# A change to a kernel

A Trainium2 kernel in raw Bass. Each change is traced through the code before it is run; then its result is given, and at the end why.

## The inputs

From the reference program:

~~~python
kernel_name = 'mk_hybrid_d2_jaxref_r8_86de9d'
~~~

The reference program's inputs, by name, type and shape:

~~~text
L0_attn_a_input_tensor: float32 [1, 2048, 128]
L0_attn_a_in_proj_w: float32 [512, 128]
L0_attn_a_conv_w: float32 [256, 4]
L0_attn_a_conv_b: float32 [256]
L0_attn_a_x_proj_w: float32 [40, 256]
L0_attn_a_dt_proj_w: float32 [256, 8]
L0_attn_a_dt_proj_b: float32 [256]
L0_attn_a_A_log: float32 [256, 16]
L0_attn_a_D: float32 [256]
L0_attn_a_out_proj_w: float32 [128, 256]
L0_attn_a_norm_w: float32 [128]
L0_attn_a_ffn_w1: float32 [512, 128]
L0_attn_a_ffn_b1: float32 [512]
L0_attn_a_ffn_w2: float32 [128, 512]
L0_attn_a_ffn_b2: float32 [128]
L0_attn_a_ffn_norm_w: float32 [128]
L0_attn_b_g_ln: float32 [128]
L0_attn_b_Wq: float32 [128, 128]
L0_attn_b_Wkv: float32 [128, 256]
L0_attn_b_Wo: float32 [128, 128]
L0_ffn_Wg: float32 [8, 128]
L0_ffn_W1: float32 [8, 256, 128]
L0_ffn_b1: float32 [8, 256]
L0_ffn_W2: float32 [8, 256, 128]
L0_ffn_b2: float32 [8, 256]
L0_ffn_W3: float32 [8, 128, 256]
L0_ffn_b3: float32 [8, 128]
L1_attn_a_W_in: float32 [128, 512]
L1_attn_a_conv_w: float32 [256, 4]
L1_attn_a_conv_b: float32 [256]
L1_attn_a_W_x: float32 [256, 40]
L1_attn_a_W_dt: float32 [8, 256]
L1_attn_a_b_dt: float32 [256]
L1_attn_a_A_log: float32 [256, 16]
L1_attn_a_D: float32 [256]
L1_attn_a_W_out: float32 [256, 128]
L1_attn_b_w_in: float32 [384, 128]
L1_attn_b_w_out: float32 [128, 128]
L1_ffn_qweights: int32 [6, 128, 128]
L1_ffn_scales: float32 [6, 128, 8]
L1_ffn_biases: float32 [6, 128]
L1_ffn_lora_a: float32 [6, 32, 128]
L1_ffn_lora_b: float32 [6, 128, 32]
L1_ffn_ln_gamma: float32 [3, 128]
L1_ffn_ln_beta: float32 [3, 128]
~~~

## The kernel

This version passes the check below. Parts that the changes do not touch are left out, as marked.

~~~python
from contextlib import ExitStack, contextmanager
import concourse.bass as bass
import numpy as np
from concourse import mybir
F32 = mybir.dt.float32
BF16 = mybir.dt.bfloat16
I32 = mybir.dt.int32
ALU = mybir.AluOpType
ACT = mybir.ActivationFunctionType
AX = mybir.AxisListType
ds = bass.ds
P = 128
TOK = 2048
NT = TOK // P
CH = 512
NC = TOK // CH
TPC = CH // P
D_IN = 256
NH2 = D_IN // P
NS = 16
# ... lines 21 to 23 left out
SPL = 3
SCT = 1024
NSC = TOK // SCT
FF = 512
NF = FF // P
NE = 8
EF = 256
NEF = EF // P
HEADS = 16
# ... lines 33 to 38 stand in the diff
SB = P // HEADS
class Memory:
    count = 0
    def __init__(self, nc, ctx, tag):
        self.nc, self.ctx, self.tag = nc, ctx, tag
# ... lines 44 to 46 left out
    def sb(self, n, shape, dt=F32):
        return self.ctx.enter_context(self.nc.sbuf_tensor(self.name(n), list(shape), dt))
    def ps(self, n, shape, dt=F32):
        return self.ctx.enter_context(self.nc.psum_tensor(self.name(n), list(shape), dt))
    def sem(self, n):
        return self.nc.alloc_semaphore(self.name(n))
@contextmanager
def fresh_semaphores(nc):
    before = nc.snapshot_sems()
# ... lines 56 to 60 left out
def chunk(c):
    return slice(c * CH, (c + 1) * CH)
class Weights(dict):
    pass
def group(m, dram, tag, names):
# ... lines 66 to 69 left out
    for n in names:
        src = dram[f"{tag}_{n}"]
# ... lines 72 to 75 left out
    for dst, src, sem in loads:
        eng.dma_start(dst[tuple(slice(None) for _ in dst.shape)], src).then_inc(sem, 16)
class LayerNorm:
    def __init__(self, m, g, x, xn, xT=None, turned=None, rounds=1, w=None, first=0, last=NC):
        self.g, self.x, self.xn, self.xT, self.turned, self.rounds, self.w = g, x, xn, xT, turned, rounds, w
        self.first, self.last = first, last
# ... lines 82 to 89 left out
    def at(self, c, r):
        return self.rounds * (c - self.first) + r
    def here(self, c):
        return self.first <= c < self.last
# ... lines 94 to 101 left out
    def moments(self, dve, c, r=0):
# ... lines 103 to 110 left out
        dve.tensor_scalar(self.var_eps[:, tiles], self.mean_var[:, tiles, 1], 1e-5, None, ALU.add).then_inc(self.var_ready, 1)
# ... lines 112 to 137 left out
    def copy(self, act, c):
# ... lines 139 to 141 left out
        act.activation(self.xT[:, chunk(c)], self.turned[:, c % 2, :], ACT.Identity,
                       scale=1.0 if self.w is None else self.w["gain"][:, 0:1]).then_inc(self.copied, 1)
def mamba(nc, g, w, tag, x, xn, finish, normed, loads=()):
    with ExitStack() as ctx:
        m = Memory(nc, ctx, tag)
        gate = m.sb("gate", [P, NH2, TOK])
        u = m.sb("u", [P, NH2, TOK])
        with ExitStack() as inner:
            mi = Memory(nc, inner, tag)
            delta = mi.sb("delta", [P, NH2, TOK])
            du = mi.sb("du", [P, NH2, TOK])
            bc3 = mi.sb("bc3", [SPL * 2 * NS, TOK], BF16)
            bc_dram = nc.dram_tensor(tag + "_bc_rows", (2 * NS, TOK), F32, kind="Internal").ap()
# ... lines 155 to 159 left out
def mamba_inputs(nc, g, w, tag, x, xn, u, gate, delta, du, bc3, bc_dram, neg_a, diag_d, normed, loads):
    with ExitStack() as ctx:
# ... lines 162 to 207 left out
        def _(pe):
            pe.wait_ge(w.loaded, w.full)
            for k, (what, c, h) in enumerate(items):
# ... lines 211 to 215 left out
                    if what == "u" or what == "gate":
# ... lines 217 to 219 left out
                        pe.matmul(bank(what, c, h), wt, xT[:, chunk(c)], start=True, stop=True).then_inc(made, 1)
# ... lines 221 to 231 left out
        def _(act):
# ... lines 233 to 242 left out
            for s in range(NC + 2):
                if 2 <= s < NC + 2:
                    c = s - 2
                    for h in range(NH2):
                        act.wait_ge(conv, tap(c, CONV - 2, h))
                        act.activation(u[:, h, chunk(c)], u[:, h, chunk(c)], ACT.Silu).then_inc(u_ready, 1)
# ... lines 249 to 260 left out
                if 2 <= s < NC + 2:
                    c = s - 2
                    act.wait_ge(made, product_made("xd", c))
                    act.activation(xd[:, chunk(c)], bank("xd", c)[0:XDBL, :], ACT.Copy).then_inc(xd_ready, 1)
                    act.wait_ge(xd_ready, c + 1)
                    if c >= 2:
                        act.wait_ge(stacked[c % 2], 16 * SPL * (c // 2))
                    act.activation(parts[:, 0, c % 2, :], xd[:, chunk(c)], ACT.Copy).then_inc(split_0, 1)
                if 1 <= s <= NC:
                    c = s - 1
                    for h in range(NH2):
                        act.wait_ge(made, product_made("gate", c, h))
                        act.activation(gate[:, h, chunk(c)], bank("gate", c, h), ACT.Silu).then_inc(gate_ready, 1)
# ... lines 274 to 278 left out
        def _(dve):
# ... lines 280 to 286 left out
            for s in range(NC + 1):
# ... lines 288 to 298 left out
                if 1 <= s <= NC:
# ... lines 300 to 303 left out
                    for k in range(CONV - 1):
                        for h in range(NH2):
                            if k:
                                dve.wait_ge(conv, tap(c, k - 1, h))
                            dve.scalar_tensor_tensor(u[:, h, chunk(c)], raw[:, h, k + c * CH:k + (c + 1) * CH],
                                                     w["conv_w"][:, h, k:k + 1], u[:, h, chunk(c)],
                                                     ALU.mult, ALU.add).then_inc(conv, 1)
            for c in range(NC):
                dve.wait_ge(delta_ready, NH2 * (c + 1))
                dve.tensor_tensor(du[:, :, chunk(c)], delta[:, :, chunk(c)], u[:, :, chunk(c)], ALU.mult).then_inc(du_ready, 1)
        @block.gpsimd
        def _(pool):
            norm.power(pool, 0)
            for s in range(STEPS):
# ... lines 318 to 324 left out
                if 2 <= s < NC + 2:
# ... lines 326 to 329 left out
                    pool.tensor_tensor(rest[:, c % 2, :], xd[:, chunk(c)], parts[:, 0, c % 2, :], ALU.subtract).then_inc(rest_ready, 1)
        @block.sync
        def _(sp):
            start_loads(sp, loads)
            for c in range(NC):
                sp.wait_ge(xd_ready, c + 1)
                sp.dma_start(bc_dram[:, chunk(c)], xd[RANK:XDBL, chunk(c)]).then_inc(c_stored, 16)
# ... lines 337 to 341 left out
            for s in range(2):
                sp.wait_ge(stacked[s], 16 * SPL * NC // 2)
            sp.wait_ge(g.late.loaded, g.late.full)
def mamba_scan(nc, g, tag, u, delta, du, bc3, bc_dram, neg_a, diag_d, gate):
    with ExitStack() as ctx:
# ... lines 347 to 352 left out
        part = [m.sb(f"part{s}", [P, CH]) for s in range(2)]
# ... lines 354 to 368 left out
        cleared = m.sem("cleared")
# ... lines 370 to 373 left out
        def time(q, first=0, last=SCT):
# ... lines 375 to 378 left out
        def _(pe):
            def rows(q):
# ... lines 381 to 409 left out
        def _(act):
            for q in range(STEPS):
# ... lines 412 to 419 left out
                act.activation(drive[:, 1, MADE[1]:SCT], part[q % 2][:, :], ACT.Copy).then_inc(part_placed, 1)
        @block.vector
        def _(dve):
            dve.memset(carry[:, :, :], 0.0).then_inc(cleared, 1)
            dve.wait_ge(cleared, 1)
            def step(q):
# ... lines 426 to 429 left out
                for h in range(NH2):
# ... lines 431 to 438 left out
                    dve.tensor_tensor_scan(state[half(q, h)][:, :], decay[half(q, h)][:, :], drive[:, h, :],
                                           carry[:, h, q % NS:q % NS + 1], ALU.mult, ALU.add).then_inc(scanned, 1)
# ... lines 441 to 481 left out
def mamba_out_add(nc, g, w, tag, x, xn, gated, raw, eff_all, bias3):
    with ExitStack() as ctx:
# ... lines 484 to 498 left out
        def _(sp):
            sp.wait_ge(parts_ready, SPL)
            for s in range(SPL):
                sp.dma_start(bias3[s:s + 1, :, :], parts[:, s, :]).then_inc(stacked, 16)
            sp.wait_ge(stacked, 16 * SPL)
# ... lines 504 to 517 left out
        def _(dve):
# ... lines 519 to 537 left out
            for c in range(NC):
                dve.wait_ge(summed, c + 1)
                xc = x[:, TPC * c:TPC * (c + 1), :]
                dve.tensor_tensor(xc, acc[:, c, :].rearrange("p (j f) -> p j f", f=P), xc, ALU.add).then_inc(added, 1)
# ... lines 542 to 549 left out
def mamba_out_ffn(nc, g, w_out, w, tag, x, xn, gated):
    with ExitStack() as ctx:
# ... lines 552 to 644 left out
        def _(dve):
# ... lines 646 to 651 left out
            def rms_of_r():
                link(dve.tensor_tensor(sq[:, :, :], r[:, :, :], r[:, :, :], ALU.mult))
                link(dve.tensor_reduce(ms[:, :], sq[:, :, :], AX.X, ALU.add))
                dve.tensor_scalar(ms[:, :], ms[:, :], 1.0 / P, 1e-12, ALU.mult, ALU.add).then_inc(ms_ready, 1)
                norms[0] += 1
                dve.wait_ge(rms_ready, norms[0])
            def first(c):
                dve.wait_ge(o_ready, c + 1)
                dve.tensor_tensor(r[:, :, :], pso[:, :].rearrange("p (j f) -> p j f", f=P),
                                  xn[:, TPC * c:TPC * (c + 1), :], ALU.add).then_inc(o_read, 1)
# ... lines 662 to 667 left out
            def second(c):
                dve.wait_ge(f2_ready, c + 1)
                dve.tensor_tensor(r[:, :, :], ps2[:, :].rearrange("p (j f) -> p j f", f=P),
                                  hm[:, TPC * c:TPC * (c + 1), :], ALU.add).then_inc(f2_read, 1)
# ... lines 672 to 677 left out
                dve.tensor_tensor(xc, r[:, :, :], xc, ALU.add).then_inc(added, 1)
# ... lines 679 to 689 left out
def moe(nc, g, w, tag, x, xn, next_rounds):
    with ExitStack() as ctx:
# ... lines 692 to 701 left out
        oT = m.sb("oT", [P, CH])
# ... lines 703 to 725 left out
        exp_done = m.sem("exp_done")
# ... lines 727 to 746 left out
        def _(pe):
# ... lines 748 to 750 left out
            def product(c, e):
                for f in range(NEF):
# ... lines 753 to 756 left out
                    pe.matmul(pso[:, :], w["w3_T"][:, e, f, :], hid[:, k % SL, :], start=k == 0,
                              stop=k == K - 1, skip_group_check=True).then_inc(hid_free, 1)
            def add_b3(c):
                pe.matmul(pso[:, :], w["b3"][:, :], comb_T[:, tokens(c)], start=False, stop=False,
                          skip_group_check=True)
# ... lines 762 to 818 left out
        def _(act):
# ... lines 820 to 826 left out
            def tail(c, more):
# ... lines 828 to 831 left out
                act.activation(oT[:, :], pso[:, :], ACT.Copy).then_inc(o_free, 1)
# ... lines 833 to 837 left out
            for k in range(K):
# ... lines 839 to 841 left out
                if k == 6:
                    act.wait_ge(gap_ready, 1)
                    act.activation(e_gap[:, :, :], gap[:, :, :], ACT.Exp).then_inc(exp_done, 1)
                if k in (11, 13):
                    for c in range(k - 11, k - 9):
                        act.wait_ge(comb_turned, c + 1)
                        act.activation(comb_T[:, chunk(c)], psp[:, c % 2, :], ACT.Copy).then_inc(comb_copied, 1)
# ... lines 849 to 852 left out
        def _(dve):
# ... lines 854 to 879 left out
            def softmax():
                dve.wait_ge(exp_done, 1)
# ... lines 882 to 884 left out
            def put_weights():
                link(dve.tensor_tensor(is0[:, :, :], is0[:, :, :], spread(weight0[:, :, :], NE), ALU.mult))
                link(dve.tensor_tensor(is1[:, :, :], is1[:, :, :], spread(weight1[:, :, :], NE), ALU.mult))
                dve.tensor_tensor(is0[:, :, :], is0[:, :, :], is1[:, :, :], ALU.add).then_inc(weights_ready, 1)
            def make_mid(c, k, slot):
# ... lines 890 to 892 left out
                dve.scalar_tensor_tensor(mid[:, slot, :], psv[:, f, :], w["b2"][:, e, f:f + 1], silu[:, k % SL, :],
                                         ALU.add, ALU.mult).then_inc(v_free, 1)
# ... lines 895 to 905 left out
            def tail(c, more):
# ... lines 907 to 911 left out
                dve.tensor_tensor(xc, pst[:, :], xc, ALU.add).then_inc(added, 1)
# ... lines 913 to 972 left out
        def _(sp):
            for c in range(NC):
                sp.wait_ge(comb_copied, c + 1)
                sp.dma_start(comb_dram[:, chunk(c)], comb_T[:, chunk(c)]).then_inc(comb_stored[c], 16)
            for c in range(NC):
                sp.wait_ge(comb_stored[c], 16)
                for e in range(NE):
# ... lines 980 to 982 left out
                    sp.dma_start(w_rows[:, n % WR, :], comb_dram[e:e + 1, chunk(c)].broadcast_to([P, CH])).then_inc(row_loaded[n % WR], 16)
def qlora_mlp(nc, g, w, tag, x, xn, more):
    with ExitStack() as ctx:
# ... lines 986 to 1018 left out
        def _(pe):
            def linear(n):
# ... lines 1021 to 1029 left out
                for j in range(TPC):
                    last = pe.matmul(psy[:, n % 2, tile(j)], hT[:, tile(TPC * c + j)], w["eff"][:, 2 * b, :],
                                     start=False, stop=True, skip_group_check=True)
# ... lines 1033 to 1064 left out
        def _(dve):
            def moments(n):
# ... lines 1067 to 1081 left out
                dve.tensor_scalar(var_eps[:, n % 2, :], mean_var[:, :, 1], 1e-5, None, ALU.add).then_inc(var_ready, 1)
            def residual(n):
                b, c = divmod(n, NC)
# ... lines 1085 to 1087 left out
                dve.scalar_tensor_tensor(hT[:, chunk(c)], psz[:, n % 2, :], w["bias_cols"][:, 2 * b + 1:2 * b + 2],
                                         hT[:, chunk(c)], ALU.add, ALU.add).then_inc(h_ready, 1)
# ... lines 1090 to 1101 left out
            for c in range(NC):
                dve.wait_ge(x_ready, c + 1)
                xc = x[:, TPC * c:TPC * (c + 1), :]
                dve.tensor_tensor(xc, psx[:, c % 2, :].rearrange("p (j f) -> p j f", f=P), xc, ALU.add).then_inc(added, 1)
# ... lines 1106 to 1147 left out
                if 1 <= n <= N:
                    normalise(n - 1)
def attention(nc, g, w, tag, dram, x, xn, alibi):
    with ExitStack() as ctx:
# ... lines 1152 to 1157 stand in the diff
        QB = 3
        LEAD = 14
        TURN = 5
        LAST = HEADS - 1
# ... lines 1162 to 1164 left out
        q_dram = nc.dram_tensor(tag + "_q_parts", (HEADS, SPL, DH, TOK), BF16, kind="Internal").ap()
        k_dram = nc.dram_tensor(tag + "_k_parts", (HEADS, DH, SPL, TOK), BF16, kind="Internal").ap()
        o_dram = nc.dram_tensor(tag + "_outputs", (HEADS, P, TOK), F32, kind="Internal").ap()
        v = m.sb("v", [P, NT, P])
        with ExitStack() as early:
            me = Memory(nc, early, tag + "pr")
            xT = me.sb("xT", [P, TOK])
            rest = [me.sb(n + "_rest", [P, 2, CH]) for n in ("q", "k")]
            parts = [me.sb(n, [P, SPL, NC, CH], BF16) for n in ("q_parts", "k_parts")]
        oT = m.sb("oT", [P, 4, TOK])
        sums = m.sb("sums", [HEADS * SB, NC, 4, JT])
        o_sb = m.sb("o_sb", [P, NC, CH])
        with ExitStack() as late:
            ml = Memory(nc, late, tag + "ou")
            total = ml.sb("total", [P, 2, CH])
# ... lines 1180 to 1187 stand in the diff
        neg_max = m.sb("neg_max", [P, NT])
        max_rest = m.sb("max_rest", [P, NT])
        max_parts = m.sb("max_parts", [P, 2, 32], BF16)
        zeros = m.sb("zeros", [SPL * 2 * NS, 32], BF16)
        max_T = m.sb("max_T", [SPL * NT, P], BF16)
        with ExitStack() as early:
            acc = Memory(nc, early, tag + "pr").ps("acc", [P, SPL, CH])
        ps_k = m.ps("ps_k", [P, KB, CH])
# ... lines 1196 to 1203 left out
        norm = LayerNorm(m, g, x, xn, xT, turned, rounds=rounds, w=None if alibi else w, first=NC - 1)
# ... lines 1205 to 1213 left out
        op_loaded = [m.sem(f"op_loaded{s}") for s in range(SLOT)]
        alibi_loaded = m.sem("alibi_loaded")
        max_loaded = [m.sem(f"max_loaded{s}") for s in range(SLOT)]
        ones_loaded = m.sem("ones_loaded")
# ... lines 1218 to 1221 left out
        max_set = m.sem("max_set")
        neg_ready = m.sem("neg_ready")
        max_ready = m.sem("max_ready")
        chain = m.sem("chain")
# ... lines 1226 to 1231 stand in the diff
        last_back = [m.sem(f"last_back{c}") for c in range(NC)]
        last_sums = [m.sem(f"last_sums{c}") for c in range(NC)]
        paired = m.sem("paired")
        summed = m.sem("summed")
        inverted = m.sem("inverted")
        spread_ready = m.sem("spread_ready")
        upper_ready = m.sem("upper_ready")
        lower_ready = m.sem("lower_ready")
        total_ready = m.sem("total_ready")
# ... lines 1241 to 1245 left out
        BACKS = 1 + NC
# ... lines 1247 to 1253 left out
        NK = len(k_items)
        ends = [max(i for i, item in enumerate(k_items) if item[0] == c) for c in range(NC)]
        begins = [0] + [e + 1 for e in ends[:-1]]
        assert NK == NQ and NK % 4 == 0
        POSITIONS = NQ * HEADS + TURN + 1
# ... lines 1259 to 1261 left out
        for p in range(POSITIONS):
            if turned_at(p) is not None:
                turn_use[turned_at(p)] = len(item_use) + len(turn_use)
            if p < NQ * HEADS:
                item_use[p] = len(item_use) + len(turn_use)
        USES = len(item_use) + len(turn_use)
        def stream(turn, item, first, last):
            for p in range(first, min(last, POSITIONS)):
                if turned_at(p) is not None:
                    turn(turned_at(p))
                if p < NQ * HEADS:
                    item(p // NQ, p % NQ)
        def pieces(n):
            c, j, first, width = k_items[n]
            if c and j == TPC * c:
                return [(0, 0, CH - P), (3, CH - P, CH)]
            return [(min(j - TPC * c, 2) if c and j > TPC * c else j % 4, first, first + width)]
        through = [sum(len(pieces(a)) for a in range(4 * (n // 4 + 1))) for n in range(NK)]
        PIECES = through[NK - 1]
        def move_sums(eng, c):
            for r in range(4):
                eng.dma_start(sums[LAST * SB:(LAST + 1) * SB, c, r, :],
# ... lines 1284 to 1286 left out
        def _(pe):
            def project(c):
                pe.wait_ge(norm.copied, c + 1)
                for o, wt in enumerate((w["wq"], w["wk"])):
                    if c:
                        pe.wait_ge(left[o], c)
                    pe.matmul(acc[:, o, :], wt[:, :], xT[:, chunk(c)], start=True, stop=True).then_inc(projected, 1)
# ... lines 1294 to 1301 left out
            def part(t, r):
                return slice(t * P + 32 * r, t * P + 32 * r + 32)
            def turn(h):
# ... lines 1305 to 1307 left out
                for r in range(2):
                    last = pe.matmul(ps_q[32 * r:32 * r + 32, use % QB, 0:P], max_parts[:, r, :], g["ident_b"][:, :],
                                     start=True, stop=True, skip_group_check=True)
                last.then_inc(q_ready, 1)
            def item(h, n):
                t, kc = q_items[n]
                use = item_use[NQ * h + n]
                width = min(CH, (t + 1) * P - kc * CH)
# ... lines 1316 to 1319 left out
                if n == 0 and h:
                    pe.wait_ge(op_loaded[h % SLOT], 16 * OPS * (h // SLOT + (h % SLOT > 0)))
                bank_free(use)
                for r in range(4):
                    last = pe.matmul(ps_q[32 * r:32 * r + 32, use % QB, 0:width], q_op[h % SLOT][0:NR, part(t, r)],
                                     k_op[h % SLOT][0:NR, kc * CH:kc * CH + width], start=True, stop=True,
                                     skip_group_check=True)
                last.then_inc(q_ready, 1)
            def scores(b):
                h, n = divmod(b, NK)
                c, j, first, width = k_items[n]
                if n == 0:
# ... lines 1332 to 1345 stand in the diff
                if n == 0:
                    pe.wait_ge(v_ready, h + 1)
# ... lines 1348 to 1353 stand in the diff
                    if c == 0 and j:
                        pe.matmul(ps_o[rows, 0, 0:first], zeros[:, :], g["sel"][:, 0:j, :], start=True, stop=True,
                                  skip_group_check=True)
                    pe.matmul(ps_o[rows, c % 2, lo:hi], vh[h % SLOT][:, j, :], probs[:, a % PSLOT, lo - first:hi - first],
                              start=j < 4, stop=j >= TPC * c, skip_group_check=True).then_inc(pv_done, 1)
            def spread(c):
# ... lines 1360 to 1362 left out
                for j in range(SB):
                    last = pe.matmul(ps_s[:, j * JT:(j + 1) * JT], g["sel_head"][:, j, :], inv[:, :], start=True, stop=True)
# ... lines 1365 to 1372 left out
            pe.wait_ge(w.loaded, w.full)
            norm.turn(pe, 0)
            for c in range(NC):
                if c + 1 < NC:
                    norm.turn(pe, c + 1)
# ... lines 1378 to 1384 stand in the diff
            for b in range(KB):
                scores(b)
            for h in range(HEADS):
                for n in range(0, NK, 4):
                    for a in range(n, n + 4):
                        b = NK * h + a
# ... lines 1391 to 1397 stand in the diff
                    if h == LAST and n == 28:
                        output(0)
                    if h == LAST and n == 32:
                        spread(1)
                    if h == LAST and n == 36:
# ... lines 1403 to 1407 left out
        def _(act):
# ... lines 1409 to 1412 left out
            def exps(b):
                h, n = divmod(b, NK)
                width = k_items[n][3]
                act.wait_ge(k_ready, b + 1)
                if b >= PSLOT:
                    act.wait_ge(pv_done, (h - (n < PSLOT)) * PIECES + through[n - PSLOT])
                act.activation(probs[:, n % PSLOT, 0:width], ps_k[:, b % KB, 0:width], ACT.Exp).then_inc(exp_done, 1)
            def output(h, c):
                act.wait_ge(pv_done, h * PIECES + through[ends[c]])
# ... lines 1422 to 1437 left out
            for h in range(HEADS):
                for n in range(NK):
                    if NK * h + n + AHEAD < NK * HEADS:
                        exps(NK * h + n + AHEAD)
                    if n in ends:
                        output(h, ends.index(n))
            act.wait_ge(o_read, NC * HEADS)
            move_sums(act, NC - 1)
        @block.vector
        def _(dve):
# ... lines 1448 to 1458 left out
            def turn(h):
                use = turn_use[h]
                dve.wait_ge(q_ready, use + 1)
                dve.tensor_copy(max_T[:, :], ps_q[0:SPL * NT, use % QB, 0:P]).then_inc(q_read, 1)
            def item(h, n):
                t, kc = q_items[n]
                use = item_use[NQ * h + n]
                width = min(CH, (t + 1) * P - kc * CH)
                dve.wait_ge(q_ready, use + 1)
                found, bank = maxes[:, t, kc:kc + 1], ps_q[:, use % QB, 0:width]
                if kc == t // TPC:
                    dve.tensor_tensor_reduce(bank, bank, g["mask_q"][:, CH - width:CH], 1.0, -3e38, ALU.add, ALU.max,
# ... lines 1471 to 1479 left out
            def invert(c):
                dve.wait_ge(last_sums[c], 16 * 4)
                dve.tensor_tensor(pair[:, :, :], sums[:, c, 0:2, :], sums[:, c, 2:4, :], ALU.add).then_inc(paired, 1)
# ... lines 1483 to 1485 left out
                dve.tensor_tensor(inv[:, :], pair[:, 0, :], pair[:, 1, :], ALU.add).then_inc(summed, 1)
                dve.wait_ge(summed, c + 1)
                dve.reciprocal(inv[:, :], inv[:, :]).then_inc(inverted, 1)
            def add_partials(c):
                s = c % 2
                dve.wait_ge(last_back[c], 16 * 4)
                if c >= 2:
                    dve.wait_ge(y_ready, c - 1)
                dve.tensor_tensor(total[:, s, :], oT[:, 0, chunk(c)], oT[:, 1, chunk(c)], ALU.add).then_inc(lower_ready, 1)
                dve.wait_ge(lower_ready, c + 1)
                dve.wait_ge(upper_ready, c + 1)
                dve.tensor_tensor(total[:, s, :], total[:, s, :], upper[:, s, :], ALU.add).then_inc(total_ready, 1)
            def divide(c):
                dve.wait_ge(total_ready, c + 1)
                dve.wait_ge(spread_ready, c + 1)
                dve.tensor_tensor(total[:, c % 2, :], total[:, c % 2, :], ps_s[:, :], ALU.mult).then_inc(normed, 1)
            def add(c):
                dve.wait_ge(y_ready, c + 1)
                xc = x[:, TPC * c:TPC * (c + 1), :]
                dve.tensor_tensor(xc, ps_y[:, c % 2, :].rearrange("p (j f) -> p j f", f=P), xc, ALU.add).then_inc(added, 1)
# ... lines 1506 to 1521 left out
            dve.wait_ge(k_ready, NK * LAST)
            dve.wait_ge(o_back, 16 * BACKS * LAST)
            for c in range(NC):
# ... lines 1525 to 1529 left out
                add(c)
# ... lines 1531 to 1534 left out
        def _(pool):
            def place(h):
                if h >= SLOT:
                    pool.wait_ge(pv_done, (h - SLOT + 1) * PIECES)
                pool.tensor_copy(vh[h % SLOT][:, :, 0:DH], v[:, :, h * DH:(h + 1) * DH]).then_inc(v_ready, 1)
            def split_maxima(h):
                def part(s):
                    return max_parts[:, :, :].rearrange("p r n -> p (r n)")[:, s * NT:(s + 1) * NT]
                pool.wait_ge(neg_ready, h + 1)
                pool.tensor_copy(part(0), neg_max[:, :]).then_inc(chain, 1)
                pool.wait_ge(chain, 3 * h + 1)
                pool.tensor_tensor(part(1), neg_max[:, :], part(0), ALU.subtract).then_inc(chain, 1)
# ... lines 1547 to 1552 stand in the diff
                pool.wait_ge(left[0], c + 1)
                pool.tensor_copy(parts[0][:, 1, c, :], rest[0][:, c % 2, :]).then_inc(second_part[0], 1)
                pool.wait_ge(second_part[0], c + 1)
                pool.tensor_tensor(parts[0][:, 2, c, :], rest[0][:, c % 2, :], parts[0][:, 1, c, :],
                                   ALU.subtract).then_inc(third_part[0], 1)
            for s in range(SLOT):
                pool.memset(vh[s][:, :, :], 0.0).then_inc(v_set, 1)
            pool.wait_ge(v_set, SLOT)
            for s in range(SLOT):
                pool.memset(vh[s][:, :, DH:DH + 1], 1.0).then_inc(v_set, 1)
            pool.wait_ge(v_set, 2 * SLOT)
# ... lines 1564 to 1580 stand in the diff
            def store_parts(c):
                for s, ready in enumerate((first_part, second_part, third_part)):
                    sp.wait_ge(ready[0], c + 1)
                    sp.dma_start(q_dram[:, s, :, chunk(c)], parts[0][:, s, c, :]).then_inc(stored[c], 16)
                for ready in (first_part, second_part, third_part):
                    sp.wait_ge(ready[1], c + 1)
                sp.dma_start(k_dram[:, :, :, chunk(c)].rearrange("h d s t -> (h d) s t"),
                             parts[1][:, :, c, :]).then_inc(stored[c], 16)
            def load_tokens(h, tokens, sem):
# ... lines 1590 to 1592 left out
                sp.dma_start(q_op[h % SLOT][0:PAIRS, tokens], q_rows.broadcast_to([SPL * DH, SPL, n])).then_inc(sem, 16)
                sp.dma_start(k_op[h % SLOT][0:PAIRS, tokens], k_rows.broadcast_to([SPL, SPL * DH, n])).then_inc(sem, 16)
            def load_alibi(h, sem):
                if alibi:
                    sp.dma_start(q_op[h % SLOT][PAIRS:NR, :], dram["alibi_q"][h:h + 1, :, :].rearrange("o r t -> (o r) t")).then_inc(sem, 16)
                    sp.dma_start(k_op[h % SLOT][PAIRS:NR, :], dram["alibi_k"][h:h + 1, :, :].rearrange("o r t -> (o r) t")).then_inc(sem, 16)
            def load(h):
                load_tokens(h, slice(0, TOK), op_loaded[h % SLOT])
                load_alibi(h, op_loaded[h % SLOT])
            def load_maxima(h):
                sp.wait_ge(q_read, turn_use[h] + 1)
                sp.dma_start(q_op[h % SLOT][NR:NR_MAX, :].rearrange("s (t p) -> s t p", p=P),
                             max_T[:, :]).then_inc(max_loaded[h % SLOT], 16)
            def store(h, c):
                sp.wait_ge(o_read, NC * h + c + 1)
                for r in range(4):
                    rows = slice(32 * r, 32 * r + DH + 1)
                    sp.dma_start(o_dram[h, rows, chunk(c)], o_sb[rows, c, :]).then_inc(o_stored[c], 16)
            def load_output(h):
                for c in range(NC):
                    sp.wait_ge(o_stored[c], (h + 1) * STORES)
                rows = o_dram[h, :, :].rearrange("(r d) t -> d r t", r=4)
                sp.dma_start(oT[h * DH:(h + 1) * DH, :, :], rows[0:DH, :, :]).then_inc(o_back, 16)
                for c in range(NC):
                    sp.dma_start(sums[h * SB:(h + 1) * SB, c, :, :],
                                 rows[DH, :, chunk(c)].rearrange("r (j t) -> j r t", j=SB)).then_inc(o_back, 16)
            def move_last(c):
                sp.wait_ge(o_read, NC * LAST + c + 1)
                if c < NC - 1:
                    move_sums(sp, c)
                for r in range(4):
# ... lines 1624 to 1630 stand in the diff
                load_tokens(0, chunk(c), head0_loaded[c])
            for c in range(NC):
                store_parts(c)
                if c:
                    load_first(c - 1)
            load_first(NC - 1)
            for h in range(1, SLOT):
                load(h)
            load_maxima(0)
            for h in range(HEADS):
                for c in range(NC):
                    if c == NC - 1:
                        if h + 1 < HEADS:
                            load_maxima(h + 1)
                        if 0 < h < LAST:
                            load_output(h - 1)
                        if h + SLOT < HEADS:
                            sp.wait_ge(k_ready, NK * (h + 1))
                            load(h + SLOT)
                    if h < LAST:
# ... lines 1651 to 1656 left out
MAMBA_FFN = ["w1_T", "b1", "w2_T", "b2_rows", "norm_w", "ffn_norm_w"]
QLORA = ["bias_cols", "gamma", "beta"]
QLORA_RAW = ["bias_0", "q_T", "scale_T", "lora_a", "lora_b_T"]
ATT0 = ["wq", "wk", "wv", "wo", "gain"]
# ... lines 1661 to 1667 stand in the diff
        m = Memory(nc, ctx, "all")
        x = m.sb("x", [P, NT, P])
        xn = m.sb("xn", [P, NT, P])
        x_loaded = m.sem("x_loaded")
        stored = m.sem("stored")
        g = group(m, dram, "c", CONST)
        g.late = group(m, dram, "c", CONST_LATE)
        g.update(g.late)
        g.norm = (m.sb("bn_stats", [P, NT, 6]), m.sb("mean_var", [P, NT, 2]), m.sb("var_eps", [P, NT]), m.sb("rstd", [P, NT]))
        m0 = group(m, dram, "m0", MAMBA)
        m0_ffn = group(m, dram, "m0", MAMBA_FFN)
        a0 = group(m, dram, "a0", ATT0)
        m1 = group(m, dram, "m1", MAMBA)
        ql = group(m, dram, "ql", QLORA)
        qr = group(m, dram, "qr", QLORA_RAW)
        a1 = group(m, dram, "a1", ATT1)
        me = group(m, dram, "me", MOE)
        ql["eff"] = m.sb("ql_eff", [P, QL, P])
        ql["bias3"] = m.sb("ql_bias3", [SPL, QL // 2, P], BF16)
        late = g.late.loads + m0_ffn.loads + me.loads + a0.loads + m1.loads + ql.loads + qr.loads + a1.loads
        with nc.Block() as block:
            @block.sync
            def _(sp):
                start_loads(sp, g.loads)
                for c in range(0, NC, 2):
                    sp.dma_start(x[:, TPC * c:TPC * (c + 1), :], dram["x"][:, TPC * c:TPC * (c + 1), :]).then_inc(x_loaded, 16)
# ... lines 1694 to 1697 left out
            def _(act):
                for c in range(1, NC, 2):
                    act.dma_start(x[:, TPC * c:TPC * (c + 1), :], dram["x"][:, TPC * c:TPC * (c + 1), :]).then_inc(x_loaded, 16)
        plan = [
            lambda: mamba(nc, g, m0, "m0", x, xn, lambda gated: mamba_out_ffn(nc, g, m0, m0_ffn, "m0o", x, xn, gated), 0, late),
            lambda: moe(nc, g, me, "e0", x, xn, 2),
            lambda: attention(nc, g, a0, "a0", dram, x, xn, False),
# ... lines 1705 to 1707 left out
            lambda: attention(nc, g, a1, "a1", dram, x, xn, True),
# ... lines 1709 to 1720 left out
def constants():
    bf = mybir.dt.np(BF16)
    k, q = np.arange(P)[:, None], np.arange(P)[None, :]
    sel = np.zeros((SPL, 2 * NS, NS, P), np.float32)
    for n in range(NS):
        sel[:, n, n] = 1
    sel_head = np.zeros((HEADS, SB, SB, HEADS, DH), np.float32)
# ... lines 1728 to 1733 stand in the diff
    qa, ka = np.zeros((HEADS, ALIBI, TOK), np.float32), np.zeros((HEADS, ALIBI, TOK), np.float32)
    rest = slopes.copy()
    for s in range(SPL):
        part = rest.astype(bf).astype(np.float32)
        rest = rest - part
        for r, p in enumerate((hi, lo)):
            row = 4 * s + 2 * r
            qa[:, row], ka[:, row] = part[:, None], p
            qa[:, row + 1], ka[:, row + 1] = p, -part[:, None]
    return {
        "c_ident": np.eye(P, dtype=np.float32),
        "c_ident_b": np.eye(P, dtype=np.float32).astype(bf),
        "c_ones_row": np.ones((1, P), np.float32),
        "c_ones_3": np.ones((SPL, P), np.float32).astype(bf),
        "c_sel": sel.reshape(SPL * 2 * NS, NS, P).astype(bf),
# ... lines 1749 to 1759 stand in the diff
        return a.reshape((a.shape[0] // P, P) + a.shape[1:]).swapaxes(0, 1)
    def rows(a):
        return np.broadcast_to(a, (P, P))
    r = {"x": i["L0_attn_a_input_tensor"][0].reshape(NT, P, P).swapaxes(0, 1)}
    a = {k[len("L0_attn_a_"):]: v for k, v in i.items() if k.startswith("L0_attn_a_")}
    r.update({
# ... lines 1766 to 1769 left out
        "m0_b2_rows": a["ffn_b2"][None], "m0_norm_w": rows(a["norm_w"]),
        "m0_ffn_norm_w": rows(a["ffn_norm_w"]),
# ... lines 1772 to 1790 left out
    r.update({
        "qr_q_T": a["qweights"].transpose(2, 0, 1),
        "qr_scale_T": np.repeat(a["scales"], P // a["scales"].shape[2], axis=2).transpose(2, 0, 1),
# ... lines 1794 to 1798 left out
def kernel(**inputs):
# ... lines 1800 to 1802 left out
    arrays, dram = {}, {}
    laid = layouts({k: np.asarray(v) for k, v in inputs.items()})
    for name, a in {**laid, **constants()}.items():
        a = np.ascontiguousarray(a)
        arrays[f"in_{name}"] = a
        dram[name] = nc.dram_tensor(f"in_{name}", a.shape, mybir.dt.from_np(a.dtype), kind="ExternalInput").ap()
    out = nc.dram_tensor("out_x", (P, NT, P), F32, kind="ExternalOutput").ap()
    build(nc, dram, out)
    r = run_bass_kernel_spmd(nc, [arrays], core_ids=[0])
    got = r.results[0]["out_x"].reshape(P, NT, P).swapaxes(0, 1).reshape(1, TOK, P)
    return np.ascontiguousarray(got)
~~~

## The check

Each version is built for the chip and then run in the instruction-level simulator with its race detector on. The run must end, and the outputs must be finite and agree with the reference within bounds. A version can fail by a data race, a semaphore race, a deadlock, NaN or inf, wrong values, a read of memory that it has not written, or a refusal by the build. The simulator fills memory that was never written with NaN and refuses most reads of bytes that still belong to an earlier tile.

## Change 1, to the kernel above

~~~diff
--- before.py
+++ after.py
@@ -33,6 +33,7 @@
 DH = P // HEADS
 PAIRS = SPL * SPL * DH
 ALIBI = 12
+STEP = 3
 NEG = -1e30
 QL = 6
 LORA = 32
@@ -1152,6 +1153,7 @@
         m = Memory(nc, ctx, tag)
         NR = PAIRS + (ALIBI if alibi else 0)
         NR_MAX = NR + SPL
+        NR_STEP = NR_MAX + STEP
         SLOT = 4
         PSLOT = 8
         KB = 3
@@ -1180,8 +1182,8 @@
             upper = ml.sb("upper", [P, 2, CH])
             pair = ml.sb("pair", [P, 2, JT])
             inv = ml.sb("inv", [P, JT])
-        q_op = [m.sb(f"q_op{s}", [NR_MAX, TOK], BF16) for s in range(SLOT)]
-        k_op = [m.sb(f"k_op{s}", [NR_MAX, TOK], BF16) for s in range(SLOT)]
+        q_op = [m.sb(f"q_op{s}", [NR_STEP, TOK], BF16) for s in range(SLOT)]
+        k_op = [m.sb(f"k_op{s}", [NR_STEP, TOK], BF16) for s in range(SLOT)]
         vh = [m.sb(f"vh{s}", [P, NT, 32]) for s in range(SLOT)]
         probs = m.sb("probs", [P, PSLOT, CH])
         maxes = m.sb("maxes", [P, NT, NC])
@@ -1226,6 +1228,7 @@
         k_ready = m.sem("k_ready")
         exp_done = m.sem("exp_done")
         pv_done = m.sem("pv_done")
+        cleared = m.sem("cleared")
         o_read = m.sem("o_read")
         o_stored = [m.sem(f"o_stored{c}") for c in range(NC)]
         o_back = m.sem("o_back")
@@ -1332,14 +1335,14 @@
                     pe.wait_ge(max_loaded[h % SLOT], 16 * (h // SLOT + 1))
                 if b >= KB:
                     pe.wait_ge(exp_done, b - KB + 1)
-                d = j - TPC * c
-                for r in range(4):
-                    last = pe.matmul(ps_k[32 * r:32 * r + 32, b % KB, 0:width], k_op[h % SLOT][:, part(j, r)],
-                                     q_op[h % SLOT][:, c * CH + first:c * CH + first + width], start=True, stop=d < 0,
-                                     skip_group_check=True)
-                for r in range(4 if d >= 0 else 0):
-                    last = pe.matmul(ps_k[32 * r:32 * r + 32, b % KB, 0:P], g["ident_b"][:, part(0, r)],
-                                     g["mask_k"][:, :], start=False, stop=True, skip_group_check=True)
+                stretches = [(NR_MAX, 0, width)]
+                if j >= TPC * c:
+                    stretches = [(NR_STEP, 0, P), (NR_MAX, P, width)]
+                for rows, lo, hi in stretches:
+                    for r in range(4 if lo < hi else 0):
+                        last = pe.matmul(ps_k[32 * r:32 * r + 32, b % KB, lo:hi], k_op[h % SLOT][0:rows, part(j, r)],
+                                         q_op[h % SLOT][0:rows, c * CH + first + lo:c * CH + first + hi],
+                                         start=True, stop=True, skip_group_check=True)
                 last.then_inc(k_ready, 1)
             def times_v(h, n):
                 c = k_items[n][0]
@@ -1348,6 +1351,8 @@
                 if n in begins and NC * h + c >= 2:
                     pe.wait_ge(o_read, NC * h + c - 1)
                 pe.wait_ge(exp_done, NK * h + n + 4)
+                if n + 3 in ends:
+                    pe.wait_ge(cleared, TPC * (NC * h + c + 1))
                 for a, (r, lo, hi) in [(a, piece) for a in range(n, n + 4) for piece in pieces(a)]:
                     j, first = k_items[a][1:3]
                     rows = slice(32 * r, 32 * r + 32)
@@ -1378,7 +1383,7 @@
                 project(c)
             pe.wait_ge(max_set, 3)
             stream(turn, item, 0, NQ + LEAD)
-            pe.wait_ge(ones_loaded, 16 * SLOT)
+            pe.wait_ge(ones_loaded, 2 * 16 * SLOT)
             pe.wait_ge(v_copied, NC)
             for o in range(2):
                 pe.wait_ge(left[o], NC)
@@ -1391,7 +1396,10 @@
                         if b + KB < NK * HEADS:
                             scores(b + KB)
                         stream(turn, item, NQ + LEAD + b, NQ + LEAD + b + 1)
-                    times_v(h, n)
+                        if a == n and b:
+                            times_v(*divmod(b - 4, NK))
+                    if h == LAST and n == NK - 4:
+                        times_v(h, n)
                     if h == LAST and n == 24:
                         pe.wait_ge(q_read, USES)
                         spread(0)
@@ -1547,6 +1555,16 @@
                 pool.tensor_tensor(max_rest[:, :], neg_max[:, :], part(0), ALU.subtract).then_inc(chain, 1)
                 pool.wait_ge(chain, 3 * h + 3)
                 pool.tensor_tensor(part(2), max_rest[:, :], part(1), ALU.subtract).then_inc(max_ready, 1)
+            def clear_later_keys(h, c):
+                for n in range(ends[c] - TPC + 1, ends[c] + 1):
+                    pool.wait_ge(exp_done, NK * h + n + 1)
+                    pool.affine_select(out=probs[:, n % PSLOT, 0:P], in_=probs[:, n % PSLOT, 0:P], pattern=[[1, P]],
+                                       compare_op=ALU.is_ge, fill=0.0, base=0, channel_multiplier=-1).then_inc(cleared, 1)
+            def add_upper(c):
+                pool.wait_ge(last_back[c], 16 * 4)
+                if c >= 2:
+                    pool.wait_ge(total_ready, c - 1)
+                pool.tensor_tensor(upper[:, c % 2, :], oT[:, 2, chunk(c)], oT[:, 3, chunk(c)], ALU.add).then_inc(upper_ready, 1)
             for r in range(rounds):
                 norm.power(pool, NC - 1, r)
             for c in range(NC):
@@ -1564,17 +1582,22 @@
             pool.wait_ge(v_copied, NC)
             pool.wait_ge(max_set, 3)
             place(0)
+            split_maxima(0)
+            place(1)
             for h in range(HEADS):
-                split_maxima(h)
-                if h + 1 < HEADS:
-                    place(h + 1)
-            pool.wait_ge(k_ready, NK * LAST)
-            pool.wait_ge(o_back, 16 * BACKS * LAST)
-            for c in range(NC):
-                pool.wait_ge(last_back[c], 16 * 4)
+                for c in range(NC):
+                    if c == 1 and h + 2 < HEADS:
+                        place(h + 2)
+                    if c == NC - 1 and h + 1 < HEADS:
+                        split_maxima(h + 1)
+                    if c == NC - 1 and h == LAST:
+                        pool.wait_ge(o_back, 16 * BACKS * LAST)
+                        add_upper(0)
+                        add_upper(1)
+                    clear_later_keys(h, c)
+            for c in range(NC):
                 if c >= 2:
-                    pool.wait_ge(total_ready, c - 1)
-                pool.tensor_tensor(upper[:, c % 2, :], oT[:, 2, chunk(c)], oT[:, 3, chunk(c)], ALU.add).then_inc(upper_ready, 1)
+                    add_upper(c)
                 ahead.power(pool, c)
         @block.sync
         def _(sp):
@@ -1624,7 +1647,8 @@
                     sp.dma_start(oT[LAST * DH:(LAST + 1) * DH, r, chunk(c)],
                                  o_sb[32 * r:32 * r + DH, c, :]).then_inc(last_back[c], 16)
             for s in range(SLOT):
-                sp.dma_start(k_op[s][NR:NR_MAX, :], dram["ones_b"]).then_inc(ones_loaded, 16)
+                sp.dma_start(k_op[s][NR:NR_STEP, :], dram["ones_steps"]).then_inc(ones_loaded, 16)
+                sp.dma_start(q_op[s][NR_MAX:NR_STEP, :], dram["steps"]).then_inc(ones_loaded, 16)
             load_alibi(0, alibi_loaded)
             def load_first(c):
                 sp.wait_ge(stored[c], 64)
@@ -1661,7 +1685,7 @@
 ATT1 = ["wq", "wk", "wv", "wo"]
 MOE = ["b1", "w1_T", "b2", "w2_T", "g_T", "w3_T", "b3"]
 CONST = ["ident", "minus_half"]
-CONST_LATE = ["ident_b", "ones_row", "ones_3", "sel", "iota", "mask_q", "mask_k", "sel_head"]
+CONST_LATE = ["ident_b", "ones_row", "ones_3", "sel", "iota", "mask_q", "sel_head"]
 def build(nc, dram, out):
     Memory.count = 0
     with ExitStack() as ctx:
@@ -1728,6 +1752,7 @@
     for h in range(HEADS):
         for b in range(SB):
             sel_head[h, b, b, h] = 1
+    later = np.arange(TOK)[None, :] % P // 32 >= np.arange(1, STEP + 1)[:, None]
     slopes = (2.0 ** (-8.0 / HEADS * (np.arange(HEADS, dtype=np.float32) + 1.0))).astype(np.float32)
     pos = np.arange(TOK)
     hi, lo = (pos // P * P).astype(np.float32), (pos % P).astype(np.float32)
@@ -1749,11 +1774,11 @@
         "c_iota": np.tile(np.arange(NE, 0, -1, dtype=np.float32), (P, 1)),
         "c_minus_half": np.full((P, NT), -0.5, np.float32),
         "c_mask_q": np.where(np.arange(CH)[None, :] - (CH - P) > k, NEG, 0.0).astype(np.float32),
-        "c_mask_k": np.where(k > q, NEG, 0.0).astype(bf),
         "c_sel_head": sel_head.reshape(P, SB, P),
         "alibi_q": qa.astype(bf),
         "alibi_k": ka.astype(bf),
-        "ones_b": np.ones((SPL, TOK), np.float32).astype(bf),
+        "ones_steps": np.concatenate([np.ones((SPL, TOK), np.float32), later.astype(np.float32)]).astype(bf),
+        "steps": np.where(later, 0.0, NEG).astype(bf),
     }
 def layouts(i):
     def halves(a):
~~~

### Trace

1. The hunks, in order.
 - `STEP = 3` and `NR_STEP = NR_MAX + STEP` are new, and `q_op`/`k_op` get NR_STEP partitions.
 - A semaphore `cleared` is added.
 - `scores` drops the `mask_k` matmuls and issues stretches with 0:NR_STEP or 0:NR_MAX rows into `ps_k`.
 - `times_v` waits on `cleared`, the `ones_loaded` wait doubles, and `times_v` runs one group later.
 - Pool gets `clear_later_keys` (in place on `probs`) and `add_upper`; its head loop is reordered and its wait `k_ready, NK * LAST` goes.
 - SP loads `ones_steps` and `steps`. `mask_k` and `ones_b` leave the constants.

2. Shapes. DH=8, so PAIRS=72. Without alibi NR=72, NR_MAX=75, NR_STEP=78; with it 84, 87, 90, all at most 128. `ones_steps` is 3+3 rows for `k_op[s][NR:NR_STEP]`, and `steps` is 3 rows for `q_op[s][NR_MAX:NR_STEP]`. Both names are in `constants()`, whose entries become `dram` entries. The free size stays 4096 B a partition, and `mask_k` frees 256 B.

3. Who writes the new rows, and does anything overwrite them? `load_tokens` writes 0:PAIRS, `load_alibi` PAIRS:NR, `load_maxima` NR:NR_MAX. Rows NR_MAX:NR_STEP are written only by the new DMAs. There are 8 of them at 16 each, 128 in all, equal to `2 * 16 * SLOT`. PE waits for that full total before the first `scores`. `item` reads 0:NR only.

4. Mask arithmetic. Key row s is 1 where the key's 32-block is at least s+1; query row s is NEG where the query's block is below s+1. The product adds NEG (key block − query block) times when the key block is later, otherwise 0. The lowest value is about -3e30, finite, and Exp gives 0. The same 32×32 block stays unmasked. `affine_select` keeps where index − partition >= 0, that is query >= key, and fills 0.0 elsewhere. A future key inside a block could raise Exp above 1, since the maximum is causal. The alibi contribution is at most about 0.71·31=22, far from fp32 overflow, and the fill replaces the value. Content-score sizes depend on weights that are not shown; overflow would need a gap above 88.

5. PSUM in `scores`. For j = 4c, stretches are [0,128) and [128,512); for j = 4c+3 the width is 128, so the second runs no matmul and `last` is the first stretch's. The second `start=True` clears bits in the same bank and quadrant. The Trainium skill's PSUM page says such a clear leaves data alone; each stretch is a complete single-matmul group, so nothing accumulates afterwards. Contraction of 75 to 90 rows puts all in one row tile, and the four r values are column tiles in different quadrants. `last` is the final matmul in order, and the tensor engine page states matmuls complete in program order.

6. Item numbering. `k_items` is in lines left out; NK = 4+8+12+16 = 40 with j ascending fits `start=j < 4, stop=j >= TPC * c`. Then `ends` = 3, 11, 23, 39, diagonal items being the last four of each chunk, with groups n = 0, 8, 20, 36. The `cleared` target TPC·(4h+c+1) gives 4 for (0,0), 16 for (0,3) and 256 for (15,3). Pool clears in just that order, four increments each.

7. Is `probs` ordered between three engines? ACT writes and increments `exp_done`; Pool waits for `NK * h + n + 1`; PE waits for `cleared`; ACT rewrites slot n%8 only after `pv_done` covers n−8. The slot agrees across heads since 40 is a multiple of 8. The columns 0:P are the diagonal block, since `first` starts there. The chain holds.

8. Can the later `times_v` deadlock? At b = 40h+n, `scores(b+3)` needs exp b, which needs the PV group starting b−8, issued at the preceding group's first trip. Then `times_v(b-4)` needs exp count b. At b+4, exp b+4 needs the group b−4, already issued. For b=0 the call is skipped; at b=40 it is `times_v(0,36)`; group (15,36) runs after its inner loop, so all 160 groups run once. ACT at end e blocks in `output` until PV of e; PE reaches that after `scores(e+4)`, needing exp e+1. ACT has done exps through e+AHEAD, which suffices for AHEAD >= 1. AHEAD itself is in a line left out; its name and use imply a positive lead.

9. Pool order against maxima. `split_maxima(h+1)` follows clear (h,2), which needs exp count 40h+24. It needs the items of head h+1, streamed by b = 40h+25 (40+14+b = 40(h+2)−1). `times_v(20)` at b=24 needs only clear (h,2), already ahead in Pool. No PV before 40(h+1) needs clear (h,3). `turn(h+1)`, taken at TURN=5, comes near b=40h+31. No cycle follows. `place(h+2)` at c=1 waits for PV of heads through h−2, long finished, and precedes head h+2's use.

10. What did the removed `k_ready` wait protect? `total` and `upper` are in `late`, released before `q_op`, so they may overlay `q_op[0]` and `q_op[1]` (4096 B each). Head 15 uses slot 3. The early write of `upper` now comes after clear (15,2), which waited for `exp_done` 624; those Exps followed `k_ready`, later in PE order than every read of slots 0 to 2. The DMAs into them were awaited by PE. The lost order is thus implied by a stronger one.

11. Does `add_upper(0)` and `add_upper(1)` before clear (15,3) stall? `last_back[0]` and `[1]` follow outputs (15,0) and (15,1), which need no clear of chunk 3. Head 14's `load_output` is in lines left out. However DVE waits `o_back` 16·5·15 before its final loop, and PE's `output(0)` at n=28 sits before the last PV groups, so that count arrives before those groups. `add_upper(2)` needs `total_ready` 1, supplied after `upper_ready` 1; `times_v(15,36)` precedes the n=36 block. Increments of `upper_ready` remain in c order.

12. Legality. `affine_select` runs on Pool over SBUF `probs`, 128 partitions by 128 fp32, in place, pattern [[1,128]] matching the shape. No PSUM operand goes to Pool. `mask_k` and `ones_b` have no other printed reader.

13. Weighing. The riskiest new access is Pool's in-place clear of `probs` between ACT and PE. It is closed by `pe.wait_ge(cleared, TPC * (NC * h + c + 1))` and ACT's `pv_done` wait. Residual doubt lies in AHEAD, item order and the last head's hidden lines. The forecast is a pass.

Verdict before the run: it passes the check (chance of passing: 86 in 100).

### Result

The version passed the check. It also gave the right result on a Trainium2 chip.

## Why change 1 passed

A near version produced NaN or inf:

~~~text
NonfiniteError: dt.float32@a1_ps_k_587_set:[[1536, 128], [1, 512]]_acted has 14 nonfinite elements, 0.0213623046875%
~~~

From that version to this one (the hunks that bear on the fault; one other is left out):

~~~diff
--- before.py
+++ after.py
@@ -34,4 +34,5 @@
 PAIRS = SPL * SPL * DH
 ALIBI = 12
+STEP = 3
 NEG = -1e30
 QL = 6
@@ -1153,4 +1154,5 @@
         NR = PAIRS + (ALIBI if alibi else 0)
         NR_MAX = NR + SPL
+        NR_STEP = NR_MAX + STEP
         SLOT = 4
         PSLOT = 8
@@ -1181,6 +1183,6 @@
             pair = ml.sb("pair", [P, 2, JT])
             inv = ml.sb("inv", [P, JT])
-        q_op = [m.sb(f"q_op{s}", [NR_MAX, TOK], BF16) for s in range(SLOT)]
-        k_op = [m.sb(f"k_op{s}", [NR_MAX, TOK], BF16) for s in range(SLOT)]
+        q_op = [m.sb(f"q_op{s}", [NR_STEP, TOK], BF16) for s in range(SLOT)]
+        k_op = [m.sb(f"k_op{s}", [NR_STEP, TOK], BF16) for s in range(SLOT)]
         vh = [m.sb(f"vh{s}", [P, NT, 32]) for s in range(SLOT)]
         probs = m.sb("probs", [P, PSLOT, CH])
@@ -1334,8 +1336,12 @@
                 if b >= KB:
                     pe.wait_ge(exp_done, b - KB + 1)
-                for r in range(4):
-                    last = pe.matmul(ps_k[32 * r:32 * r + 32, b % KB, 0:width], k_op[h % SLOT][:, part(j, r)],
-                                     q_op[h % SLOT][:, c * CH + first:c * CH + first + width], start=True, stop=True,
-                                     skip_group_check=True)
+                stretches = [(NR_MAX, 0, width)]
+                if j >= TPC * c:
+                    stretches = [(NR_STEP, 0, P), (NR_MAX, P, width)]
+                for rows, lo, hi in stretches:
+                    for r in range(4 if lo < hi else 0):
+                        last = pe.matmul(ps_k[32 * r:32 * r + 32, b % KB, lo:hi], k_op[h % SLOT][0:rows, part(j, r)],
+                                         q_op[h % SLOT][0:rows, c * CH + first + lo:c * CH + first + hi],
+                                         start=True, stop=True, skip_group_check=True)
                 last.then_inc(k_ready, 1)
             def times_v(h, n):
@@ -1642,5 +1648,6 @@
                                  o_sb[32 * r:32 * r + DH, c, :]).then_inc(last_back[c], 16)
             for s in range(SLOT):
-                sp.dma_start(k_op[s][NR:NR_MAX, :], dram["ones_b"]).then_inc(ones_loaded, 16)
+                sp.dma_start(k_op[s][NR:NR_STEP, :], dram["ones_steps"]).then_inc(ones_loaded, 16)
+                sp.dma_start(q_op[s][NR_MAX:NR_STEP, :], dram["steps"]).then_inc(ones_loaded, 16)
             load_alibi(0, alibi_loaded)
             def load_first(c):
@@ -1746,4 +1753,5 @@
         for b in range(SB):
             sel_head[h, b, b, h] = 1
+    later = np.arange(TOK)[None, :] % P // 32 >= np.arange(1, STEP + 1)[:, None]
     slopes = (2.0 ** (-8.0 / HEADS * (np.arange(HEADS, dtype=np.float32) + 1.0))).astype(np.float32)
     pos = np.arange(TOK)
@@ -1770,5 +1778,6 @@
         "alibi_q": qa.astype(bf),
         "alibi_k": ka.astype(bf),
-        "ones_b": np.ones((SPL, TOK), np.float32).astype(bf),
+        "ones_steps": np.concatenate([np.ones((SPL, TOK), np.float32), later.astype(np.float32)]).astype(bf),
+        "steps": np.where(later, 0.0, NEG).astype(bf),
     }
 def layouts(i):
~~~

The place most easily broken is the Exp of a diagonal block. `affine_select` zeroes later keys only after ACT has applied Exp, so without an earlier mask Exp meets their raw scores, while the subtracted maximum covers allowed keys only. With alibi, `qa` and `ka` give a later key the positive bias slope·(key − query). The first slope is 2^-0.5, about 0.707. Inside a 128-wide block the distance reaches 127, a bias of about 89.8, and fp32 Exp overflows above about 88.7.

The near version ran only unmasked matmuls over NR_MAX rows, four to an item. Its message names `a1_ps_k`, the alibi attention, after the activation: 14 of 65536 elements, the printed 0.02136%. It names no head; the first, with the steepest slope, is likely.

`stretches = [(NR_STEP, 0, P), (NR_MAX, P, width)]` keeps it finite. The rows from `later` and `"steps": np.where(later, 0.0, NEG)` add NEG once for each 32-key block by which the key is later, so those elements give 0. The later keys left are at most 31 away, a bias of about 21.9, and their finite Exp is replaced by the fill. The deciding rule, fp32 range before a late clear, comes from the code's constants and the message.

The trace in hindsight. Step 4 decided it: it derived the stepped mask, bounded the remaining alibi bias at "0.71·31=22" and saw that the fill replaces the value. It did not work out the 127-key case, about 89.8, that the steps prevent, and step 13 ranked the ordering of the clear above the overflow. Steps 6 and 7 rested on the left-out `k_items`, step 8 on AHEAD, step 11 on the hidden lines of the last head. The passing run settles these for the checker, along with the content-score doubt in step 4 for the tested inputs; the chip gave the right result too.

To carry over. When a causal mask moves from before Exp to a clear after it, bound the largest masked score, positional bias included, against the fp32 range of Exp: a later zero fill does not stop Exp itself from producing inf.
